# A change to a kernel

A Trainium2 kernel in raw Bass. Each change is traced through the code before it is run; then its result is given, and at the end why.

## The inputs

From the reference program:

~~~python
kernel_name = 'mk_xattn_seq_d4_seqx_r8_687a22'
~~~

The reference program's inputs, by name, type and shape:

~~~text
x: float32 [4, 256, 256]
ctx_2048: float32 [4, 64, 256]
mask_BxS2_ik0: int32 [4, 64]
mask_BxS2_bf1: bool [4, 64]
L0_xattn_q_w: float32 [256, 256]
L0_xattn_q_b: float32 [256]
L0_xattn_kv_w: float32 [256, 512]
L0_xattn_kv_b: float32 [512]
L0_xattn_out_w: float32 [256, 256]
L0_xattn_out_b: float32 [256]
L0_xattn_postnorm_w: float32 [256]
L0_xattn_mlp_w1: float32 [256, 1024]
L0_xattn_mlp_b1: float32 [1024]
L0_xattn_mlp_w2: float32 [1024, 256]
L0_xattn_mlp_b2: float32 [256]
L1_xattn_ln1_scale: float32 [256]
L1_xattn_ln1_offset: float32 [256]
L1_xattn_wq1: float32 [256, 2048]
L1_xattn_bq1: float32 [2048]
L1_xattn_wk1: float32 [256, 2048]
L1_xattn_bk1: float32 [2048]
L1_xattn_wv1: float32 [256, 2048]
L1_xattn_bv1: float32 [2048]
L1_xattn_wo1: float32 [2048, 256]
L1_xattn_bo1: float32 [256]
L1_xattn_bias_k1: float32 [1, 1, 16, 128]
L1_xattn_bias_v1: float32 [1, 1, 16, 128]
L1_xattn_ln2_scale: float32 [256]
L1_xattn_ln2_offset: float32 [256]
L1_xattn_wq2: float32 [256, 2048]
L1_xattn_bq2: float32 [2048]
L1_xattn_wk2: float32 [256, 2048]
L1_xattn_bk2: float32 [2048]
L1_xattn_wv2: float32 [256, 2048]
L1_xattn_bv2: float32 [2048]
L1_xattn_wo2: float32 [2048, 256]
L1_xattn_bo2: float32 [256]
L1_xattn_bias_k2: float32 [1, 1, 16, 128]
L1_xattn_bias_v2: float32 [1, 1, 16, 128]
L1_xattn_ln_mlp_scale: float32 [256]
L1_xattn_ln_mlp_offset: float32 [256]
L1_xattn_w_fc1: float32 [256, 1024]
L1_xattn_b_fc1: float32 [1024]
L1_xattn_w_fc2: float32 [1024, 256]
L1_xattn_b_fc2: float32 [256]
L2_xattn_ln1_w: float32 [256]
L2_xattn_ln1_b: float32 [256]
L2_xattn_q_w: float32 [256, 256]
L2_xattn_q_b: float32 [256]
L2_xattn_k_w: float32 [256, 256]
L2_xattn_k_b: float32 [256]
L2_xattn_v_w: float32 [256, 256]
L2_xattn_v_b: float32 [256]
L2_xattn_cproj_w: float32 [256, 256]
L2_xattn_cproj_b: float32 [256]
L2_xattn_ln2_w: float32 [256]
L2_xattn_ln2_b: float32 [256]
L2_xattn_fc_w: float32 [256, 1024]
L2_xattn_fc_b: float32 [1024]
L2_xattn_proj_w: float32 [1024, 256]
L2_xattn_proj_b: float32 [256]
L3_xattn_ln1_scale: float32 [256]
L3_xattn_ln1_offset: float32 [256]
L3_xattn_wq1: float32 [256, 2048]
L3_xattn_bq1: float32 [2048]
L3_xattn_wk1: float32 [256, 2048]
L3_xattn_bk1: float32 [2048]
L3_xattn_wv1: float32 [256, 2048]
L3_xattn_bv1: float32 [2048]
L3_xattn_wo1: float32 [2048, 256]
L3_xattn_bo1: float32 [256]
L3_xattn_bias_k1: float32 [1, 1, 16, 128]
L3_xattn_bias_v1: float32 [1, 1, 16, 128]
L3_xattn_ln2_scale: float32 [256]
L3_xattn_ln2_offset: float32 [256]
L3_xattn_wq2: float32 [256, 2048]
L3_xattn_bq2: float32 [2048]
L3_xattn_wk2: float32 [256, 2048]
L3_xattn_bk2: float32 [2048]
L3_xattn_wv2: float32 [256, 2048]
L3_xattn_bv2: float32 [2048]
L3_xattn_wo2: float32 [2048, 256]
L3_xattn_bo2: float32 [256]
L3_xattn_bias_k2: float32 [1, 1, 16, 128]
L3_xattn_bias_v2: float32 [1, 1, 16, 128]
L3_xattn_ln_mlp_scale: float32 [256]
L3_xattn_ln_mlp_offset: float32 [256]
L3_xattn_w_fc1: float32 [256, 1024]
L3_xattn_b_fc1: float32 [1024]
L3_xattn_w_fc2: float32 [1024, 256]
L3_xattn_b_fc2: float32 [256]
~~~

## The kernel

This version passes the check below. Parts that the changes do not touch are left out, as marked.

~~~python
import numpy as np
from contextlib import ExitStack
import concourse.bass as bass
from concourse import mybir
F32 = mybir.dt.float32
F32R = mybir.dt.float32r
I32 = mybir.dt.int32
U8 = mybir.dt.uint8
ACT = mybir.ActivationFunctionType
ALU = mybir.AluOpType
AX = mybir.AxisListType
P = 128
D = 256
DH = D // P
B = 4
S = 256
C = 64
TOK = B * S
TILES = TOK // P
H = 16
PAIRS = H // 2
HD = 16
HK = 128
F = 1024
FT = F // P
# ... lines 26 to 32 left out
COLS = {}
def _col(name, n):
    COLS[name] = (sum(w for _, w in COLS.values()), n)
# ... lines 36 to 38 left out
for _l in ("L1", "L3"):
    _col(f"{_l}_ln_mlp_scale", DH)
    _col(f"{_l}_ln_mlp_offset", DH)
    _col(f"{_l}_b_fc1", FT)
# ... lines 43 to 46 left out
_col("L0_mlp_b1", FT)
_col("L2_ln1_w", DH)
_col("L2_ln1_b", DH)
_col("L2_q_b", DH)
# ... lines 51 to 54 left out
_col("L2_fc_b", FT)
_col("zero", DH)
NCOLS = sum(w for _, w in COLS.values())
ROWS = ["L0_out_b", "L0_mlp_b2", "L1_b_fc2", "L2_cproj_b", "L2_proj_b", "L3_b_fc2"]
UPDATES = [("L0", TILES), ("M0", B), ("T0", TILES), ("T1", TILES), ("M1", B),
           ("L2", TILES), ("M2", B), ("T2", TILES), ("T3", TILES), ("M3", B)]
def rows_before(phase):
    n = 0
    for name, k in UPDATES:
        if name == phase:
# ... lines 65 to 67 left out
def norms_before(phase):
    n = 0
    for name, k in UPDATES[1:]:
        if name == phase:
            return n
        n += k
    return n
def build(nc, t):
    ctx = ExitStack()
    with ctx:
        def sb(name, shape, dt=F32):
            return ctx.enter_context(nc.sbuf_tensor(name, shape, dt))
        def sem(name):
            return ctx.enter_context(nc.semaphore(name))
        x = sb("x", [P, TILES, D])
        ctxT = sb("ctxT", [P, 2, DH, B * C])
        cols = sb("cols", [P, NCOLS])
        brow = sb("brow", [P, len(ROWS), D])
# ... lines 86 to 92 stand in the diff
        mask_f = sb("mask_f", [P, B * C])
        mask0 = sb("mask0", [P, B * C], F32R)
        mask2 = sb("mask2", [P, B * C], F32R)
        def overlay(name, shape, dt):
# ... lines 97 to 99 left out
        arena = sb("arena", [P, 16384])
        A = arena[:, 0:8192].rearrange("p (d g r s k) -> p d g r s k", d=DH, g=2, r=PAIRS, s=4)
        VW = arena[:, 8192:16384].rearrange("p (b r n) -> p b r n", b=B, r=PAIRS)
        oT0 = arena[:, 0:2 * 2 * DH * P].rearrange("p (k u d n) -> p k u d n", k=2, u=2, d=DH)
        kinT = arena[:, 2048:4608].rearrange("p (d b n) -> p d b n", d=DH, b=B)
        w0 = arena[:, 4608:5632].rearrange("p (w d n) -> p w d n", w=2, d=DH)
        V0 = arena[:, 5632:10752].rearrange("p (b t r c) -> p b t r c", b=B, t=VT0, r=PAIRS)
        vw0 = arena[:, 10752:11264].rearrange("p (d r e c) -> p d r e c", d=DH, r=PAIRS, e=2)
        ow0 = arena[:, 11264:11776].rearrange("p (d n) -> p d n", d=DH)
        prob0 = arena[:, 11776:11776 + 4 * 2 * KEYS0].rearrange("p (k n) -> p k n", k=4)
        x0 = arena[:, 14336:16384].rearrange("p (t n) -> p t n", t=TILES)
# ... lines 111 to 120 left out
        KC = arena[:, 9728:10752].rearrange("p (m b n) -> p m b n", m=DH, b=B)
        VC = arena[:, 11776:12800].rearrange("p (b r e c) -> p b r e c", b=B, r=PAIRS, e=2)
        ctxD = arena[:, 14912:15936].rearrange("p (d b n) -> p d b n", d=DH, b=B)
# ... lines 124 to 136 left out
        w2L = overlay("w2L", [P, FT, D], F32R)
        w2 = sb("w2", [P, FT, D])
        w1H = sb("w1H", [P, DH, F], F32R)
        w2H = sb("w2H", [P, FT, D], F32R)
# ... lines 141 to 150 left out
        neg_half = sb("neg_half", [P, 2])
# ... lines 152 to 154 left out
        pT = pT_all[:, 0:2 * 8 * P].rearrange("p (k c n) -> p k c n", k=2, c=8)
        early_slots = pT_all[:, :].rearrange("p (k n) -> p k n", k=4)
        def pT0(n):
            k = n % 8
            if k < 4:
                return early_slots[:, k, :]
            if k == 4:
# ... lines 162 to 174 stand in the diff
        hidH = arena_r[:, 5632:9728].rearrange("p (k f n) -> p k f n", k=2, f=FT)
        ps = ctx.enter_context(nc.psum_tensor("ps", [P, 8, 512], F32))
        spare_k = nc.dram_tensor("spare_k", (B, 2, 2, P, KEYS0), F32).ap()
        spare_q = nc.dram_tensor("spare_q", (B, 2, 2, P, S), F32).ap()
# ... lines 179 to 189 left out
        pool_set = sem("pool_set")
# ... lines 191 to 233 left out
        z_ready = sem("z_ready")
        zT_ps = sem("zT_ps")
# ... lines 236 to 248 left out
        pT_act = sem("pT_act")
        o_ps = sem("o_ps")
        rows_done = sem("rows_done")
        kc_clear = sem("kc_clear")
# ... lines 253 to 258 stand in the diff
        zm_ready = sem("zm_ready")
        zmT_ps = sem("zmT_ps")
        hm_ready = sem("hm_ready")
        hH_step = sem("hH_step")
# ... lines 263 to 270 left out
        def col(name, i=0, n=1):
            at = COLS[name][0] + i
            return cols[:, at:at + n]
        PASSES = ((0, 0), (0, 1), (1, 0))
        HALF = H // 2 * C
        def up_slot(l, b, f):
            if b == 0 and l > 0:
                bank, half = ((0, 1, 2, 5)[f // 2], f % 2)
            else:
                bank, half = f // 2, f % 2
            return ps[:, bank, half * 256:(half + 1) * 256]
# ... lines 282 to 301 left out
        def _(sp):
# ... lines 303 to 308 left out
            sp.dma_start(arena[:, 10752:11264].rearrange("p (d n) -> p d n", d=DH), t["vw0"]).then_inc(in_vw0, 16)
# ... lines 310 to 324 left out
            def spread0(b, m):
# ... lines 326 to 343 left out
                for block, part in enumerate((0, 0, 1)):
                    for e in range(2):
                        at = 32 * block + 16 * e
                        sp.dma_start(Q0[at:at + 16, m, :, e, :].bitcast(F32),
# ... lines 348 to 352 left out
            sp.wait_ge(pool_set, 1)
            sp.dma_start(first_q[96:97, :].bitcast(F32).rearrange("p (k n) -> p k n", n=P),
                         ones[96:97, :].unsqueeze(1).broadcast_to([1, 32, P])).then_inc(row_set, 16)
# ... lines 356 to 385 left out
        @block.gpsimd
        def _(pool):
            g = nc.gpsimd
            g.memset(ones[:, :], 1.0).then_inc(pool_set, 1)
# ... lines 390 to 405 stand in the diff
                g.tensor_tensor(dst[:, n, :], x[:, n, :], brow[:, ROWS.index(name), :], ALU.add).then_inc(xb_ready, 1)
            pool.wait_ge(in_vec, 64)
            def keys(a, heads):
                scale, shift = lnb[:, a % 2, 0, 0:D], lnb[:, a % 2, 1, 0:D]
                for h in heads:
                    n = a * H + h
                    k = n % 2
                    if h == 0:
                        pool.wait_ge(in_ln, 16 * (a + 1))
                        g.tensor_tensor(shift, shift, scale, ALU.subtract).then_inc(g_ready, 1)
# ... lines 416 to 418 left out
                    g.tensor_tensor(u[:, k, :], ring[:, n % RING, 512:768], scale, ALU.mult).then_inc(u_ready, 1)
# ... lines 420 to 424 left out
                    else:
                        pool.wait_ge(vacc_ready, n)
                        g.tensor_tensor(vacc[:, :], vacc[:, :], vpart[:, k, :], ALU.add).then_inc(vacc_ready, 1)
            def split_weights(l, j):
                c, high = j // 2, j % 2 == 0
                part = slice(c % 2 * 512, c % 2 * 512 + 512)
                two = slice(2 * (c - 4), 2 * (c - 4) + 2)
# ... lines 432 to 439 left out
                    g.tensor_copy(wH, w).then_inc(w_step, 1)
                else:
                    pool.wait_ge(w_step, 8 * l + c + 1)
                    g.tensor_tensor(wL, w, wH.bitcast(F32), ALU.subtract).then_inc(w_split, 1)
# ... lines 444 to 449 stand in the diff
                pool.wait_ge(rinv0_ready, n + 1)
                w = prob0[:, n % 4, :].rearrange("p (e c) -> p e c", e=2)
                g.tensor_tensor(w, w, rinv[:, n % 2, 0:2].unsqueeze(2).broadcast_to([P, 2, KEYS0]), ALU.mult)\
                    .then_inc(w0_pool, 1)
# ... lines 454 to 459 left out
                if n in (53, 55):
                    power("M0", (n - 53) // 2, 2)
            def first_norms(a):
                power(f"T{a}", 0, 1)
                power(f"T{a}", 1, 1)
            def tokens(a):
                for n in range(TILES):
                    k = n % 2
                    if n + 3 < TILES:
                        power(f"T{a}", n + 3, 1)
                    if n == 0:
                        pool.wait_ge(crow_ready, a + 1)
                    pool.wait_ge(z_ready, SEQ[a] * TILES + n + 1)
                    g.tensor_tensor(x[:, n, :], x[:, n, :], crow[:, :], ALU.add).then_inc(xb_ready, 1)
                    pool.wait_ge(rinv_ready, 8 * a + n + 1)
                    pm = prob[:, k, 0:HALF].rearrange("p (h c) -> p h c", c=C)
                    g.tensor_tensor(pm, pm, rinv[:, k, 0:H // 2].unsqueeze(2).broadcast_to([P, H // 2, C]), ALU.mult)\
# ... lines 477 to 480 left out
                    if a % 2 == 1 and n >= TILES - 3 and n < TILES - 1:
                        power(f"M{a}", n - (TILES - 3), 2)
            def mlp_rows(l, name):
                for b in range(B):
                    if b + 2 < B:
                        power(f"M{l}", b + 2, 2)
# ... lines 487 to 490 left out
                    for pair in range(FT // 2):
                        two = slice(2 * pair, 2 * pair + 2)
                        pool.wait_ge(hid_ready, (l * B + b) * FT + 2 * pair + 2)
                        g.tensor_tensor(hidL[:, (b + 1) % 2, two, :], hid[:, (b + 1) % 2, two, :], hidH[:, b % 2, two, :].bitcast(F32),
                                        ALU.subtract).then_inc(hidL_ready, 1)
# ... lines 496 to 501 stand in the diff
            keys(0, range(2))
            power("T0", 2, 1)
            keys(0, range(2, H))
            tokens(0)
            first_norms(1)
            keys(1, range(2))
            power("T1", 2, 1)
# ... lines 509 to 519 stand in the diff
                    for j in range(4 * n - 16, 4 * n - 12):
                        split_weights(2, j)
            power("M2", 0, 2)
            power("M2", 1, 2)
# ... lines 524 to 526 left out
            power("T2", 2, 1)
# ... lines 528 to 531 left out
            power("T3", 2, 1)
# ... lines 533 to 536 left out
        def _(pe):
            mm = nc.tensor.matmul
            def project():
                for n, (kind, i) in enumerate(JOBS):
                    if n == NJ - 1:
                        pe.wait_ge(rows_done, rows_before("L2"))
                    o = ps[:, n, :]
                    if kind == "kc":
                        for d in range(DH):
                            last = mm(o[:, 0:B * C], wp2[:, d, D + i * P:D + (i + 1) * P], ctxT[:, 0, d, :],
                                      start=(d == 0), stop=(d == 1))
                        last.then_inc(proj_ps, 1)
                    else:
                        for d in range(DH):
                            mm(o[:, 0:D], ctxD[:, d, i, :], vw2[:, 0, d, :], start=(d == 0), stop=False)
                        mm(o[:, 0:D], ones[0:1, :], bo[:, 4, :], start=False, stop=True).then_inc(proj_ps, 1)
            def turn_m(l, b):
# ... lines 554 to 557 left out
                for d in range(DH):
                    for u in range(2):
                        at = d * 256 + u * P
                        last = nc.tensor.transpose(ps[:, turn_bank(l, b), at:at + P],
                                                   z[:, k, u, d * P:(d + 1) * P], ident[:, :])
                last.then_inc(zmT_ps, 1)
            def up(l, b, fs):
                n, k = l * B + b, b % 2
                if fs[0] == 0:
                    pe.wait_ge(hs_ready, n + 1)
                    if b == 0:
                        pe.wait_ge(w_split, 8 * l + 4)
                for f in fs:
                    if b >= 1 and f % 2 == 0:
                        pe.wait_ge(hid_ready, (n - 1) * FT + f + 2)
                    block = slice(f * P, (f + 1) * P)
                    o = up_slot(l, b, f)
                    for d in range(DH):
                        mm(o, w1H[:, d, block], hH[:, k, d, :], start=(d == 0), stop=False)
                        mm(o, w1H[:, d, block], hL[:, k, d, :], start=False, stop=False)
                        last = mm(o, w1L[:, d, block], hH[:, k, d, :], start=False, stop=(d == 1))
                    last.then_inc(f1_ps, 1)
                    if f == FT // 2 - 1 and 1 <= b < B - 1:
                        turn_m(l, b + 1)
            def down(l, b):
# ... lines 583 to 587 left out
                for u in range(2):
                    at = slice(u * P, (u + 1) * P)
                    for f in range(FT):
                        if u == 0 and f % 2 == 0:
                            pe.wait_ge(hidL_ready, (n * FT + f) // 2 + 1)
# ... lines 593 to 597 left out
            def attend0():
# ... lines 599 to 607 left out
                def values_of(b, j):
                    o = v0_out(b, j)
                    if j < 2:
                        for v in range(2):
                            for d in range(DH):
                                at = C * j + v * P
# ... lines 614 to 646 left out
                def values(n):
                    pe.wait_ge(pt0_ready, n + 4)
                    if n % 16 == 0:
                        pe.wait_ge(v0_ready, 3 * (n // 16) + 3)
                    if n % 8 == 0 and n > 0:
                        pe.wait_ge(o0_ready, n // 8)
                    for c in range(VT0):
                        for i in range(n, n + 4):
                            b, r, u = step0(i)
                            at = slice(32 * (r % 4), 32 * (r % 4) + 32)
                            last = mm(ps[at, 6, u * P:(u + 1) * P], V0[:, b, c, r, :], pT0(i)[:, c * P:(c + 1) * P],
                                      start=(c == 0), stop=(c == VT0 - 1))
                    last.then_inc(pv0_ps, 1)
# ... lines 660 to 741 left out
            def turn_z(tile, n):
                k, at = tile % 2, 256 if tile == 1 else 0
                pe.wait_ge(z_ready, n + 1)
# ... lines 745 to 749 left out
                last.then_inc(zT_ps, 1)
# ... lines 751 to 781 left out
            def tokens(a, seq):
                base = seq * TILES
                pe.wait_ge(a_act, H * (a + 1))
                def constant_row():
                    pe.wait_ge(vacc_ready, H * (a + 1))
                    mm(ps[:, 6, 0:D], ones[:, :], vacc[:, :], start=True, stop=False)
                    mm(ps[:, 6, 0:D], ones[0:1, :], bo[:, a, :], start=False, stop=True).then_inc(crow_ps, 1)
                def scores(g):
# ... lines 790 to 797 left out
                    for half in range(2):
# ... lines 799 to 803 left out
                        last.then_inc(s_half if half == 0 else s_ps, 1)
# ... lines 805 to 828 left out
                for i in range(1, TILES + 1):
# ... lines 830 to 838 left out
                    elif a % 2 == 1:
                        if i == TILES - 1:
                            turn_m(a, 1)
                            pe.wait_ge(s_used, base + TILES - 1)
                            up(a, 0, range(0, 4))
                        else:
                            pe.wait_ge(s_used, base + TILES)
                            up(a, 0, range(4, FT))
# ... lines 847 to 854 left out
            def attend2(seq):
                base = seq * TILES
                def queries(g):
                    pe.wait_ge(h_ready, base + g + 1)
                    if g >= 1:
                        pe.wait_ge(s2_half, g)
                    for m in range(DH):
                        for d in range(DH):
                            last = mm(ps[:, 0, D + m * P:D + (m + 1) * P], wp2[:, d, m * P:(m + 1) * P],
                                      hT[:, g % 2, d, 0:P], start=(d == 0), stop=(d == 1))
                    last.then_inc(q_ps, 1)
                def scores(g):
                    k, b = g % 2, g // 2
                    pe.wait_ge(q_ready, g + 1)
                    if g >= 1:
                        pe.wait_ge(s_used, base + g)
                    for j in range(4):
                        at = slice(32 * j, 32 * j + 1)
                        mm(ps[:, j, 0:D], ones_r[at, :], mask2[at, b * C:(b + 1) * C].unsqueeze(1).broadcast_to([1, 4, C]),
                           start=True, stop=False)
                    for m in range(DH):
                        for j in range(4):
                            at = slice(32 * j, 32 * j + 32)
                            last = mm(ps[:, j, m * P:(m + 1) * P], qT2[at, k, m, :], KC[at, m, b, :],
# ... lines 879 to 887 left out
                    last.then_inc(pT_ps, 1)
                def values(g):
                    n, k, b = base + g, g % 2, g // 2
                    pe.wait_ge(pT_act, n + 1)
# ... lines 892 to 904 stand in the diff
                        pe.wait_ge(rows_done, rows_before("L2") + g)
                    if g < 4:
                        pe.wait_ge(h_ready, base + g + 6 if g < 3 else base + TILES)
                    else:
                        pe.wait_ge(s_used, base + TILES)
                    for d in range(DH):
                        last = mm(out2(g), oT[:, g % 2, d, :], vw2[:, 1, d, :], start=(d == 0), stop=(d == 1))
                    last.then_inc(o_ps, 1)
                def turn_z2(g):
                    if g >= 1:
                        pe.wait_ge(h_ready, base + g)
                    if g >= 6:
                        pe.wait_ge(rows_done, rows_before("L2") + g - 5)
                    pe.wait_ge(z_ready, base + g + 1)
# ... lines 919 to 921 left out
                    last.then_inc(zT_ps, 1)
                turn_z2(0)
                pe.wait_ge(in_l2, 48)
                project()
                pe.wait_ge(proj_act, 1)
                queries(0)
                turn_z2(1)
# ... lines 929 to 940 stand in the diff
                    elif i == TILES:
# ... lines 942 to 954 stand in the diff
                base = l * B
                for i in range(1, B + 1):
                    if i == 1 and l == 2:
                        up(l, i, range(0, 6))
                        pe.wait_ge(rows_done, rows_before(f"M{l}"))
                        up(l, i, range(6, FT))
                    elif i < B:
                        up(l, i, range(FT))
                    elif l % 2 == 0:
                        pe.wait_ge(hid_ready, (base + B - 1) * FT + 4)
# ... lines 965 to 984 left out
        def job_out(eng, copy, n):
            kind, i = JOBS[n]
            o = ps[:, n, :]
            if kind == "kc":
                for e in range(2):
                    last = copy(KC[:, i, :, e * C:(e + 1) * C], o[:, 0:B * C].rearrange("p (b n) -> p b n", b=B),
                                col("L2_parity", e), col("L2_k_b", 2 * e + i))
                return last
            ov = o[:, 0:D].rearrange("p (r e c) -> p r e c", r=PAIRS, e=2)
            copy(VC[0:C, i, :, 0, 0:HD], ov[0:C, :, 0, :], None, None)
            return copy(VC[C:P, i, :, 1, 0:HD], ov[C:P, :, 1, :], None, None)
        @block.scalar
        def _(act):
            a_ = nc.scalar.activation
            def copy(out, in_, scale, bias):
                if bias is None:
                    return a_(out, in_, ACT.Copy)
                return a_(out, in_, ACT.Identity, scale=scale, bias=bias)
            act.wait_ge(pool_set, 1)
            a_(mx2[:, 0, 0:1], ones[:, 0:1], ACT.Exp)
            act.wait_ge(in_vec, 64)
            def base0(t):
                m, w = t // 2 % 2, t % 2
                b, at = t // 4, slice(KEYS0, KEYS0 + S) if w else slice(0, KEYS0)
# ... lines 1009 to 1013 left out
                a_(HL[:, m, 0, at], base0_out(t), ACT.Identity,
                   bias=qb0[:, m:m + 1] if w else col("L0_k_b", m)).then_inc(base_copied, 1)
# ... lines 1016 to 1025 left out
            def exp0(n):
# ... lines 1027 to 1031 left out
                for e in range(2):
                    last = a_(prob0[:, n % 4, e * KEYS0:(e + 1) * KEYS0], ps[:, 2 * (n % 2) + e, 0:KEYS0], ACT.Exp,
                              bias=nb[:, n % 2, e:e + 1], scale=-1.0, accum_out=sm[:, n % 2, e:e + 1])
                last.then_inc(p0_ready, 1)
            def values0(half):
                b, d = half // 2, half % 2
                act.wait_ge(pv0_ps, 2 * (half + 1))
                if b >= 2 and d == 0:
                    act.wait_ge(o_ps, 2 * (b - 1))
                a_(oT0[:, b % 2, :, d, :], ps[:, 6, 0:2 * P].rearrange("p (u n) -> p u n", u=2), ACT.Identity,
                   bias=col("L0_v_b", d)).then_inc(o0_ready, 1)
            MLP = (("L0_postnorm_w", "zero", "L0_mlp_b1", ACT.Gelu_apprx_tanh),
# ... lines 1044 to 1055 left out
            def gelus(l, b, fs):
                n = l * B + b
                _, _, bias, gelu = MLP[l]
                for f in fs:
                    if f % 2 == 0:
                        act.wait_ge(f1_ps, n * FT + f + 2)
                    a_(hidH[:, b % 2, f, :], up_slot(l, b, f), gelu, bias=col(bias, f))
                    a_(hid[:, (b + 1) % 2, f, :], up_slot(l, b, f), gelu, bias=col(bias, f)).then_inc(hid_ready, 1)
                    if f == FT // 2 - 1 and 1 <= b < B - 1:
                        turned_m(l, b + 1)
# ... lines 1066 to 1092 left out
            def plus_one(n):
                at = 256 if n % TILES == 1 else 0
                act.wait_ge(zT_ps, n + (2 if n % TILES == 0 else 1))
                a_(hT[:, n % 2, :, 0:P], ps[:, 7, at:at + D].rearrange("p (d n) -> p d n", d=DH), ACT.Identity,
                   bias=ones[:, 0:1]).then_inc(h_ready, 1)
            def scaled(n, scale, offset, bank=7):
                k = n % 2
                act.wait_ge(zT_ps, n + 1)
                for d in range(DH):
                    last = a_(hT[:, k, d, 0:P], ps[:, bank, d * P:(d + 1) * P], ACT.Identity,
                              scale=col(scale, d), bias=col(offset, d))
                last.then_inc(h_ready, 1)
# ... lines 1105 to 1109 left out
            def keys(a, seq):
# ... lines 1111 to 1113 left out
                for step in range(H + 1):
                    n = a * H + step
                    k = n % 2
                    if step < H:
# ... lines 1118 to 1120 left out
                        a_(KT[:, k, 0, :], ps[:, k, 0:B * C], ACT.Identity, bias=kvd[:, 0, n:n + 1]).then_inc(k_ready, 1)
                        if n >= 2:
                            act.wait_ge(vw_ps, n - 1)
                        a_(VT[:, k, :], ps[:, k, 256:512], ACT.Identity, bias=kvd[:, 1, n:n + 1]).then_inc(v_ready, 1)
                        if n >= 2:
                            act.wait_ge(vacc_ready, n - 1)
                        a_(vpart[:, k, :], ring[:, n % RING, WO:WO + D], ACT.Copy, scale=col(f"{l}_bias_v{i}", step))\
                            .then_inc(vpart_ready, 1)
                    if step >= 1:
# ... lines 1130 to 1132 left out
                        slots = slice(0, 4, 3) if h % 2 == 0 else slice(1, 3)
                        a_(A[:, :, :, h // 2, slots, :].rearrange("p d g s k -> p (d g) s k"),
                           ps[:, 2 + k, :].rearrange("p (dg s k) -> p dg s k", dg=4, s=2), ACT.Copy).then_inc(a_act, 1)
                        act.wait_ge(vw_ps, n + 1)
                        a_(VW[C:P, 1 - h % 2:B:2, h // 2, :], ps[C:P, 4 + k, :].rearrange("p (g n) -> p g n", g=2),
                           ACT.Copy).then_inc(vw_act, 1)
# ... lines 1139 to 1141 left out
            def tokens(a, seq):
                base = seq * TILES
                scale = float(HK) ** -0.5
                def turned_p(g):
                    n, k = base + g, g % 2
                    act.wait_ge(pT_ps, n + 1)
                    for half in range(2):
                        last = a_(pT[:, k, 4 * half:4 * half + 4, :],
                                  ps[:, 3 + half, :].rearrange("p (c n) -> p c n", c=4), ACT.Copy)
                    last.then_inc(pT_act, 1)
                for g in range(TILES):
                    n, k = base + g, g % 2
                    act.wait_ge(sub_half, 8 * a + g + 1)
                    a_(prob[:, k, 0:HALF], prob[:, k, 0:HALF], ACT.Exp, scale=-scale).then_inc(e_half, 1)
                    act.wait_ge(s_used, n + 1)
                    a_(prob[:, k, HALF:H * C], prob[:, k, HALF:H * C], ACT.Exp, scale=-scale)
                    act.wait_ge(mx2_ready, 8 * a + g + 1)
                    a_(prob[:, k, H * C:PN], mx2[:, k, :], ACT.Exp, scale=-scale).then_inc(e_ready, 1)
# ... lines 1160 to 1165 left out
                if a % 2 == 1:
                    turned_m(a, 1)
                    gelus(a, 0, range(0, 4))
                turned_p(TILES - 1)
                if a % 2 == 1:
                    gelus(a, 0, range(4, FT))
# ... lines 1172 to 1183 stand in the diff
                        for half in range(2):
# ... lines 1185 to 1203 stand in the diff
            keys(1, 1)
            tokens(1, 1)
            mlp(1)
            attend2(2)
# ... lines 1208 to 1214 left out
        def _(dve):
            v = nc.vector
            steps = [0]
            def link(ins):
                steps[0] += 1
                ins.then_inc(dve_step, 1)
                dve.wait_ge(dve_step, steps[0])
            def copy(out, in_, scale, bias):
                if bias is None:
                    return v.tensor_copy(out, in_)
                return v.tensor_scalar(out, in_, scale, bias, ALU.mult, ALU.add)
            v.memset(Q0[0:96, :, :, :, :].bitcast(F32), 0.0).then_inc(q0_set, 1)
            dve.wait_ge(in_base, 32)
            v.tensor_scalar(w0[:, 1, :, :], w0[:, 1, :, :], -1.0 / HD, None, ALU.mult).then_inc(w0_scaled, 1)
            dve.wait_ge(in_vec, 64)
            v.tensor_scalar(qb0[:, :], col("L0_q_b", 0, DH), -1.0 / HD, None, ALU.mult).then_inc(w0_scaled, 1)
            at_k, at_bias = COLS["L1_bk1"][0], COLS["L1_bias_k1"][0]
            v.tensor_tensor(kvd[:, :, :].rearrange("p w n -> p (w n)"), cols[:, at_k:at_k + 8 * H],
                            cols[:, at_bias:at_bias + 8 * H], ALU.subtract).then_inc(kvd_ready, 1)
            link(v.tensor_copy(mask_f[:, :], mask_i[:, :]))
            link(v.tensor_scalar(mask0[:, :], mask_f[:, :], 0.0, -MASKED, ALU.is_equal, ALU.mult))
            link(v.tensor_copy(mask_f[:, :], mask_u[:, :]))
            v.tensor_scalar(mask2[:, :], mask_f[:, :], 0.0, MASKED, ALU.is_equal, ALU.mult).then_inc(mask_ready, 1)
            def split0(t):
                m, w = t // 2 % 2, t % 2
                at = slice(KEYS0, KEYS0 + S) if w else slice(0, KEYS0)
                dve.wait_ge(base_copied, t + 1)
                v.scalar_tensor_tensor(HL[:, m, 1, at], base0_out(t),
                                       qb0[:, m:m + 1] if w else col("L0_k_b", m), HL[:, m, 0, at].bitcast(F32),
                                       ALU.add, ALU.subtract).then_inc(hl_ready, 1)
# ... lines 1245 to 1257 left out
            def invert0(n):
# ... lines 1259 to 1262 left out
                v.reciprocal(rinv[:, k, 0:2], sm[:, k, 0:2]).then_inc(rinv0_ready, 1)
            def rows0(g):
# ... lines 1265 to 1267 left out
                v.tensor_tensor(x0[:, g, :], ps[:, bank, 256:512], x0[:, g, :], ALU.add).then_inc(rows_done, 1)
# ... lines 1269 to 1279 left out
            def mlp_spread(l, b):
# ... lines 1281 to 1283 left out
                last.then_inc(var_ready, 1)
            def mlp_z(l, b):
# ... lines 1286 to 1289 left out
                elif l >= 1:
                    dve.wait_ge(zT_ps, (1, 2, 4)[l - 1] * TILES + TILES - 1 + b)
                dve.wait_ge(rstd_ready, norms_before(f"M{l}") + b + 1)
# ... lines 1293 to 1300 left out
            for i in range(N + 3):
# ... lines 1302 to 1318 left out
                elif i in (56, 58):
                    mlp_z(0, (i - 56) // 2)
                elif i == N:
                    mlp_split(0, 0)
            def weights(a, h):
# ... lines 1324 to 1329 left out
                link(v.tensor_tensor_reduce(sq[:, :], ring[:, n % RING, 2 * D:WO], lnb[:, a % 2, 1, :], 1.0 / D, 0.0,
                                            ALU.mult, ALU.add, rho[:, k:k + 1]))
# ... lines 1332 to 1334 left out
                link(v.tensor_scalar(wq[:, k, 0, :], u[:, k, :], rho[:, k:k + 1], None, ALU.add))
                v.scalar_tensor_tensor(wq[:, k, 1, :], u[:, k, :], rho[:, k:k + 1], wq[:, k, 0, :].bitcast(F32),
                                       ALU.add, ALU.subtract).then_inc(wq_ready, 1)
            def keys_rest(a, h):
                n = a * H + h
                dve.wait_ge(v_ready, n + 1)
                v.scalar_tensor_tensor(KT[:, n % 2, 1, :], ps[:, n % 2, 0:B * C], kvd[:, 0, n:n + 1],
                                       KT[:, n % 2, 0, :].bitcast(F32), ALU.add, ALU.subtract).then_inc(k_rest, 1)
            def mlp(l):
                base = l * B
                def add(b):
                    dve.wait_ge(f2_ps, base + b + 1)
                    dve.wait_ge(xb_ready, TILES * XB_AT[f"M{l}"] + 2 * b + 2)
                    v.tensor_tensor(x[:, 2 * b:2 * b + 2, :], ps[:, 5:7, 0:D], x[:, 2 * b:2 * b + 2, :], ALU.add)\
                        .then_inc(rows_done, 1)
                mlp_split(l, 1)
                for b in range(B):
# ... lines 1352 to 1356 left out
                    if b >= 1:
                        if b + 1 < B:
                            mlp_split(l, b + 1)
                        add(b - 1)
                if l == 1:
                    dve.wait_ge(zmT_ps, base + B)
                    dve.wait_ge(rows_done, rows_before("M1") + B // 2 + 1)
                    first_z2()
                if l % 2 == 0:
                    dve.wait_ge(zmT_ps, base + B)
# ... lines 1367 to 1377 stand in the diff
                between()
                weights(a, 0)
                tile_z(f"T{a}", seq * TILES, 0)
                tile_z(f"T{a}", seq * TILES + 1, 1)
                tile_spread(2)
                keys_rest(a, 0)
            def keys(a, seq):
                for h in range(H):
                    n = a * H + h
                    k, par = n % 2, h % 2
                    if h + 1 < H:
                        weights(a, h + 1)
                        keys_rest(a, h + 1)
# ... lines 1391 to 1396 stand in the diff
                k = g % 2
                if n >= 2:
                    dve.wait_ge(zT_ps, n - 1)
                dve.wait_ge(rstd_ready, norms_before(phase) + g + 1)
                normalise(z[:, k, 0, :], x[:, g, :], k, 0, False).then_inc(z_ready, 1)
            def tokens(a, seq):
                base = seq * TILES
                def softmax(g):
                    n, k = base + g, g % 2
                    main = [ps[:, SCORES[k][half], :].rearrange("p (h c) -> p h c", c=C) for half in range(2)]
                    pm = [prob[:, k, half * HALF:(half + 1) * HALF].rearrange("p (h c) -> p h c", c=C)
                          for half in range(2)]
                    part = [slice(0, H // 2), slice(H // 2, H)]
                    def of(stats, half):
                        return stats[:, k, part[half]].unsqueeze(2).broadcast_to([P, H // 2, C])
                    for half in range(2):
                        if half == 0:
# ... lines 1414 to 1416 left out
                        link(v.tensor_reduce(mx[:, k, part[half]], main[half], AX.X, ALU.max))
                        v.scalar_tensor_tensor(pm[half], of(mx, half), 0.0, main[half], ALU.max, ALU.subtract)\
                            .then_inc(sub_half if half == 0 else s_used, 1)
# ... lines 1420 to 1426 left out
                    v.tensor_reduce(sm[:, k, part[0]], pm[0], AX.X, ALU.add)
                    dve.wait_ge(e_ready, n + 1)
                    link(v.tensor_reduce(sm[:, k, part[1]], pm[1], AX.X, ALU.add))
                    link(v.tensor_tensor(sm[:, k, :], sm[:, k, :], prob[:, k, H * C:PN], ALU.add))
                    v.reciprocal(rinv[:, k, :], sm[:, k, :]).then_inc(rinv_ready, 1)
                    dve.wait_ge(rinv_ready, 8 * a + g + 1)
                    v.tensor_tensor(pm[1], pm[1], of(rinv, 1), ALU.mult).then_inc(p_half, 1)
                def add(g):
                    dve.wait_ge(o_ps, TILES + base + g + 1)
                    dve.wait_ge(xb_ready, TILES * XB_AT[f"T{a}"] + g + 1)
                    v.tensor_tensor(x[:, g, :], ps[:, 6, 0:D], x[:, g, :], ALU.add).then_inc(rows_done, 1)
                for g in range(TILES):
                    if g + 2 < TILES:
                        tile_z(f"T{a}", base + g + 2, g + 2)
                    if g + 3 < TILES:
                        tile_spread(g + 3)
# ... lines 1443 to 1445 left out
                    elif a % 2 == 1 and g == TILES - 2:
# ... lines 1447 to 1449 left out
                    elif a % 2 == 1 and g == TILES - 1:
                        mlp_z(a, 1)
                    softmax(g)
                    if g >= 2:
                        add(g - 2)
                if a % 2 == 1:
                    add(TILES - 2)
                    add(TILES - 1)
                else:
                    first_tiles(a + 1, seq + 1, lambda: add(TILES - 2))
# ... lines 1460 to 1482 stand in the diff
                        for half in range(2):
                            two = slice(2 * half, 2 * half + 2)
                            main = ps[:, two, 0:D].rearrange("p j (m c) -> p j m c", c=C)
                            mj = mx[:, k, :].rearrange("p (j m) -> p j m", j=4)[:, two]
                            pm = prob[:, k, 0:H * C].rearrange("p (j m c) -> p j m c", j=4, c=C)[:, two]
# ... lines 1488 to 1508 stand in the diff
                    elif i == TILES - 2:
                        mlp_z(2, 0)
                        dve.wait_ge(rows_done, rows_before("L2") + 4)
                        mlp_spread(2, 1)
                    elif i == TILES - 1:
                        mlp_z(2, 1)
            XB_AT = {"M0": 1, "T0": 2, "T1": 3, "M1": 4, "L2": 5, "M2": 6, "T2": 7, "T3": 8, "M3": 9}
# ... lines 1516 to 1532 left out
def _of_parity(v):
    out = np.zeros((2, H, HD), v.dtype)
    for e in range(2):
        out[e, e::2] = v.reshape(H, HD)[e::2]
    return out.reshape(2 * DH, P).T
def _layout(i):
# ... lines 1539 to 1548 left out
    for name, (at, n) in COLS.items():
# ... lines 1550 to 1553 left out
        elif name == "L0_v_b":
            v = kvb[:, 1].reshape(n, P).T
        elif name == "L2_k_b":
            v = _of_parity(i[name])
        elif name == "L2_parity":
# ... lines 1559 to 1609 left out
~~~

## The check

Each version is built for the chip and then run in the instruction-level simulator with its race detector on. The run must end, and the outputs must be finite and agree with the reference within bounds. A version can fail by a data race, a semaphore race, a deadlock, NaN or inf, wrong values, a read of memory that it has not written, or a refusal by the build. The simulator fills memory that was never written with NaN and refuses most reads of bytes that still belong to an earlier tile.

## Change 1, to the kernel above

~~~diff
--- before.py
+++ after.py
@@ -86,7 +86,8 @@
         ident = sb("ident", [P, P])
         ones = sb("ones", [P, P])
         ones_r = sb("ones_r", [P, P], F32R)
-        sums_of = sb("sums_of", [P, 2 * HD])
+        sums_of = sb("sums_of", [P, 2, 2, 2, 8])
+        spread_of = sb("spread_of", [P, 2, 2, HD])
         qb0 = sb("qb0", [P, DH])
         mask_i = sb("mask_i", [P, B * C], I32)
         mask_u = sb("mask_u", [P, B * C], U8)
@@ -162,13 +163,18 @@
                 return arena[:, 1024:1024 + VT0 * P]
             at = 2 * 4 * KEYS0 + (k - 5) * VT0 * P
             return late_slots[:, at:at + VT0 * P]
+        stat2 = sb("stat2", [P, TILES, 6])
+        mv2 = sb("mv2", [P, TILES, 2])
+        var2 = sb("var2", [P, TILES])
+        rstd2 = sb("rstd2", [P, TILES])
         mx = sb("mx", [P, 2, H])
         mx2 = sb("mx2", [P, 2, H])
         sm = sb("sm", [P, 2, H])
         rinv = sb("rinv", [P, 2, H])
         nb = sb("nb", [P, 2, 2])
         qT2 = arena[:, 4096:4608].rearrange("p (k m n) -> p k m n", k=2, m=DH)
-        inv2 = arena[:, 4608:5120].rearrange("p (k n) -> p k n", k=2)
+        inv2 = arena[:, 4608:4736]
+        inv2_all = arena[:, 4736:4992].rearrange("p (d n) -> p d n", d=DH)
         oT = sb("oT", [P, 2, DH, P])
         hid = arena[:, 0:4096].rearrange("p (k f n) -> p k f n", k=2, f=FT)
         hidL = arena_r[:, 0:4096].rearrange("p (k f n) -> p k f n", k=2, f=FT)
@@ -253,6 +259,9 @@
         q_ps = sem("q_ps")
         q_ready = sem("q_ready")
         pv_ps = sem("pv_ps")
+        inv2_ready = sem("inv2_ready")
+        inv2_ps = sem("inv2_ps")
+        inv2_act = sem("inv2_act")
         oT_ready = sem("oT_ready")
         var_ready = sem("var_ready")
         rstd_ready = sem("rstd_ready")
@@ -390,16 +399,18 @@
             g.memset(V0, 0.0).then_inc(pool_set, 1)
             g.memset(ident[:, :], 0.0).then_inc(pool_set, 1)
             g.memset(neg_one[:, :], -1.0).then_inc(pool_set, 1)
-            g.memset(sums_of[:, :], 0.0).then_inc(pool_set, 1)
+            g.memset(sums_of[:, :, :, :, :], 0.0).then_inc(pool_set, 1)
             pool.wait_ge(pool_set, 5)
             g.affine_select(out=ident[:, :], in_=ident[:, :], compare_op=ALU.not_equal, fill=1.0,
                             base=0, pattern=[[-1, P]], channel_multiplier=1).then_inc(pool_set, 1)
             g.tensor_copy(ones_r[:, :], ones[:, :]).then_inc(pool_set, 1)
             g.memset(lnb[:, :, 1, D:D + 1], 1.0).then_inc(pool_set, 1)
-            g.memset(sums_of[0:C, 0:HD], 1.0).then_inc(pool_set, 1)
-            pool.wait_ge(pool_set, 9)
-            g.memset(sums_of[C:P, HD:2 * HD], 1.0).then_inc(pool_set, 1)
-            pool.wait_ge(pool_set, 10)
+            g.memset(sums_of[0:C, 0, 0, 0, :], 1.0).then_inc(pool_set, 1)
+            g.memset(sums_of[0:C, 1, 1, 0, :], 1.0).then_inc(pool_set, 1)
+            for m in range(2):
+                pool.wait_ge(pool_set, 10 + m)
+                g.memset(sums_of[C:P, m, m, 1, :], 1.0).then_inc(pool_set, 1)
+            pool.wait_ge(pool_set, 12)
             g.memset(neg_half[:, :], -0.5).then_inc(consts_ready, 1)
             pool.wait_ge(consts_ready, 1)
             def add_row(dst, n, name):
@@ -444,6 +455,9 @@
             def power(phase, i, width):
                 n, k = norms_before(phase) + i, i % 2
                 pool.wait_ge(var_ready, n + 1)
+                if phase == "L2":
+                    g.tensor_tensor(rstd2[:, i:i + 1], var2[:, i:i + 1], neg_half[:, 0:1], ALU.pow).then_inc(rstd_ready, 1)
+                    return
                 g.tensor_tensor(rstd[:, k, 0:width], var[:, k, 0:width], neg_half[:, 0:width], ALU.pow)\
                     .then_inc(rstd_ready, 1)
             for n in range(TILES * PAIRS):
@@ -496,6 +510,13 @@
                     if l == 1 and b == 1:
                         pool.wait_ge(rows_done, rows_before("M1"))
                         g.memset(arena[:, 11776:12800], 0.0).then_inc(kc_clear, 1)
+                        g.memset(spread_of[:, :, :, :], 0.0).then_inc(kc_clear, 1)
+                        for j in range(4):
+                            pool.wait_ge(kc_clear, 2 + j)
+                            g.affine_select(out=spread_of[:, :, :, :], in_=spread_of[:, :, :, :],
+                                            compare_op=ALU.not_equal, fill=1.0, base=-32 * j,
+                                            pattern=[[-HD, 2], [-8, 2], [0, HD]], channel_multiplier=1)\
+                                .then_inc(kc_clear, 1)
             pool.wait_ge(xb_ready, TILES)
             mlp_rows(0, "L0_mlp_b2")
             first_norms(0)
@@ -509,11 +530,11 @@
             keys(1, range(2, H))
             tokens(1)
             mlp_rows(1, "L1_b_fc2")
-            power("L2", 0, 1)
-            power("L2", 1, 1)
+            for n in range(6):
+                power("L2", n, 1)
             for n in range(TILES):
-                if n + 2 < TILES:
-                    power("L2", n + 2, 1)
+                if n < 2:
+                    power("L2", n + 6, 1)
                 pool.wait_ge(z_ready, 2 * TILES + n + 1)
                 add_row(x, n, "L2_cproj_b")
                 if n >= 4:
@@ -892,13 +913,24 @@
                     if g >= 1:
                         pe.wait_ge(oT_ready, g)
                     for m in range(DH):
-                        for w in range(2):
-                            for j in range(4):
-                                at = slice(32 * j, 32 * j + 32)
-                                what = VC[:, b, 4 * m + j, :, :].rearrange("p e c -> p (e c)") if w == 0 else sums_of[:, :]
-                                last = mm(ps[at, 4, w * D + m * P:w * D + (m + 1) * P], what, pT[:, k, 2 * j + m, :],
-                                          start=True, stop=True)
+                        for j in range(4):
+                            at = slice(32 * j, 32 * j + 32)
+                            mm(ps[at, 4, m * P:(m + 1) * P], VC[:, b, 4 * m + j, :, :].rearrange("p e c -> p (e c)"),
+                               pT[:, k, 2 * j + m, :], start=True, stop=True)
+                    for m in range(DH):
+                        for j in range(4):
+                            at = slice(32 * j, 32 * j + 32)
+                            last = mm(ps[at, 4, D:D + P], sums_of[:, m, :, :, :].rearrange("p a e t -> p (a e t)"),
+                                      pT[:, k, 2 * j + m, :], start=(m == 0), stop=(m == 1))
                     last.then_inc(pv_ps, 1)
+                def inverses(g):
+                    pe.wait_ge(inv2_ready, g + 1)
+                    for m in range(DH):
+                        for j in range(4):
+                            at = slice(32 * j, 32 * j + 32)
+                            last = mm(ps[at, 4, D + m * P:D + (m + 1) * P],
+                                      spread_of[at, m, :, :].rearrange("p e t -> p (e t)"), inv2[at, :], start=True, stop=True)
+                    last.then_inc(inv2_ps, 1)
                 def output(g):
                     pe.wait_ge(oT_ready, g + 1)
                     if g >= 1:
@@ -929,12 +961,16 @@
                 pe.wait_ge(proj_act, NJ // 2)
                 pe.wait_ge(proj_dve, NJ // 2)
                 for i in range(TILES + 3):
+                    if 3 <= i <= TILES:
+                        inverses(i - 3)
                     if i < TILES:
                         scores(i)
                     if 1 <= i <= TILES:
                         turn_p(i - 1)
                     if i + 2 < TILES:
                         turn_z2(i + 2)
+                    if i + 1 < TILES:
+                        queries(i + 1)
                     if i == TILES - 1:
                         pe.wait_ge(rows_done, rows_before("L2") + 4)
                         turn_m(2, 0)
@@ -942,13 +978,15 @@
                         turn_m(2, 1)
                     if 2 <= i <= TILES + 1:
                         values(i - 2)
-                    if i + 1 < TILES:
-                        queries(i + 1)
                     if i == TILES:
                         pe.wait_ge(s_used, base + TILES)
-                        up(2, 0, range(0, 4))
+                        up(2, 0, range(0, 2))
+                        inverses(TILES - 2)
+                        up(2, 0, range(2, 4))
                     elif i == TILES + 1:
-                        up(2, 0, range(4, FT))
+                        up(2, 0, range(4, 6))
+                        inverses(TILES - 1)
+                        up(2, 0, range(6, FT))
                     if i >= 3:
                         output(i - 3)
             def mlp(l):
@@ -1172,12 +1210,23 @@
             def attend2(seq):
                 base = seq * TILES
                 scaled(base, "L2_ln1_w", "L2_ln1_b")
-                act.wait_ge(kc_clear, 1)
+                act.wait_ge(kc_clear, 6)
                 for n in range(0, NJ, 2):
                     act.wait_ge(proj_ps, n + 1)
                     job_out(act, copy, n).then_inc(proj_act, 1)
+                def queries(g):
+                    act.wait_ge(q_ps, g + 1)
+                    for m in range(DH):
+                        last = a_(qT2[:, g % 2, m, :], ps[:, 0, D + m * P:D + (m + 1) * P], ACT.Identity, bias=col("L2_q_b", m))
+                    last.then_inc(q_ready, 1)
+                queries(0)
                 scaled(base + 1, "L2_ln1_w", "L2_ln1_b")
-                for i in range(TILES + 2):
+                for i in range(TILES + 3):
+                    if i >= 3:
+                        act.wait_ge(inv2_ps, i - 2)
+                        if i >= 4:
+                            act.wait_ge(oT_ready, i - 3)
+                        a_(inv2_all, ps[:, 4, D:2 * D].rearrange("p (d n) -> p d n", d=DH), ACT.Copy).then_inc(inv2_act, 1)
                     if 1 <= i <= TILES:
                         n, k = base + i - 1, (i - 1) % 2
                         act.wait_ge(pT_ps, n + 1)
@@ -1185,19 +1234,21 @@
                             last = a_(pT[:, k, 4 * half:4 * half + 4, :],
                                       ps[:, 5 + half, :].rearrange("p (c n) -> p c n", c=4), ACT.Copy)
                         last.then_inc(pT_act, 1)
-                    if i + 2 < TILES:
-                        scaled(base + i + 2, "L2_ln1_w", "L2_ln1_b")
+                    if i + 1 < TILES:
+                        queries(i + 1)
                     if i < TILES:
                         n, k = base + i, i % 2
                         act.wait_ge(s_used, n + 1)
                         a_(prob[:, k, 0:H * C], prob[:, k, 0:H * C], ACT.Exp, scale=float(HD) ** -0.5)\
                             .then_inc(e_ready, 1)
+                    if i + 2 < TILES:
+                        scaled(base + i + 2, "L2_ln1_w", "L2_ln1_b")
                     if i == TILES - 1:
                         turned_m(2, 0)
                     elif i == TILES:
                         turned_m(2, 1)
-                        gelus(2, 0, range(0, 4))
-                gelus(2, 0, range(4, FT))
+                    elif i > TILES:
+                        gelus(2, 0, range(4 * (i - TILES - 1), 4 * (i - TILES)))
             mlp(0)
             keys(0, 0)
             tokens(0, 0)
@@ -1367,11 +1418,12 @@
                     first_tiles(l, 3 * l // 2, lambda: None)
                 add(B - 1)
             def first_z2():
-                tile_spread(0)
-                tile_spread(1)
-                for g in range(2):
-                    tile_z("L2", 2 * TILES + g, g)
-                    tile_spread(g + 2)
+                tile_spread2(0)
+                tile_spread2(1)
+                tile_z2(0)
+                tile_z2(1)
+                for g in range(2, 6):
+                    tile_spread2(g)
             def first_tiles(a, seq, between):
                 tile_spread(0)
                 tile_spread(1)
@@ -1391,6 +1443,15 @@
                     dve.wait_ge(vw_ps, n + 1)
                     v.tensor_copy(VW[0:C, par:B:2, h // 2, :], ps[0:C, 4 + k, :].rearrange("p (g n) -> p g n", g=2))\
                         .then_inc(vw_dve, 1)
+            def tile_spread2(g):
+                link(v.bn_stats(stat2[:, g, :], x[:, g, :]))
+                link(v.bn_aggr(mv2[:, g, :], stat2[:, g, :]))
+                v.tensor_scalar(var2[:, g:g + 1], mv2[:, g, 1:2], 1e-5, None, ALU.add).then_inc(var_ready, 1)
+            def tile_z2(g):
+                dve.wait_ge(zT_ps, 2 * TILES + g - 1)
+                dve.wait_ge(rstd_ready, norms_before("L2") + g + 1)
+                v.tensor_scalar(z[:, g % 2, 0, :], x[:, g, :], mv2[:, g, 0:1], rstd2[:, g:g + 1], ALU.subtract, ALU.mult)\
+                    .then_inc(z_ready, 1)
             def tile_spread(g):
                 spread(x[:, g, :], g % 2, 0, False).then_inc(var_ready, 1)
             def tile_z(phase, n, g):
@@ -1460,23 +1521,20 @@
                     add(TILES - 1)
             def attend2(seq):
                 base = seq * TILES
-                dve.wait_ge(kc_clear, 1)
+                dve.wait_ge(kc_clear, 6)
                 for n in range(1, NJ, 2):
                     dve.wait_ge(proj_ps, n + 1)
                     job_out(dve, copy, n).then_inc(proj_dve, 1)
-                def queries(g):
-                    dve.wait_ge(q_ps, g + 1)
-                    v.tensor_tensor(qT2[:, g % 2, :, :], ps[:, 0, D:2 * D].rearrange("p (m n) -> p m n", m=DH),
-                                    col("L2_q_b", 0, DH).unsqueeze(2).broadcast_to([P, DH, P]), ALU.add)\
-                        .then_inc(q_ready, 1)
                 def values(g):
-                    dve.wait_ge(pv_ps, g + 1)
-                    link(v.reciprocal(inv2[:, g % 2, :], ps[:, 4, D:2 * D]))
-                    v.tensor_tensor(oT[:, g % 2, :, :], ps[:, 4, 0:D].rearrange("p (d n) -> p d n", d=DH),
-                                    inv2[:, g % 2, :].rearrange("p (d n) -> p d n", d=DH), ALU.mult).then_inc(oT_ready, 1)
-                tile_z("L2", base + 2, 2)
-                queries(0)
+                    dve.wait_ge(inv2_act, g + 1)
+                    v.tensor_tensor(oT[:, g % 2, :, :], ps[:, 4, 0:D].rearrange("p (d n) -> p d n", d=DH), inv2_all, ALU.mult)\
+                        .then_inc(oT_ready, 1)
+                for g in range(6, TILES):
+                    tile_spread2(g)
+                tile_z2(2)
                 for i in range(TILES + 3):
+                    if i >= TILES:
+                        values(i - 3)
                     if i < TILES:
                         k = i % 2
                         dve.wait_ge(s_ps, base + i + 1)
@@ -1488,21 +1546,20 @@
                             link(v.tensor_reduce(mj, main, AX.X, ALU.max))
                             v.tensor_tensor(pm, main, mj.unsqueeze(3).broadcast_to([P, 2, 4, C]), ALU.subtract)\
                                 .then_inc(s2_half if half == 0 else s_used, 1)
+                            if half == 0 and i >= 3:
+                                values(i - 3)
                     if i == TILES:
                         mlp_split(2, 0)
-                    if i >= 3:
-                        values(i - 3)
-                    if i + 1 < TILES:
-                        queries(i + 1)
+                    if 2 <= i < TILES + 2:
+                        dve.wait_ge(pv_ps, i - 1)
+                        v.reciprocal(inv2, ps[:, 4, D:D + P]).then_inc(inv2_ready, 1)
                     if i >= 3:
                         g = i - 3
                         dve.wait_ge(o_ps, TILES + base + g + 1)
                         dve.wait_ge(xb_ready, TILES * XB_AT["L2"] + g + 1)
                         v.tensor_tensor(x[:, g, :], out2(g), x[:, g, :], ALU.add).then_inc(rows_done, 1)
-                    if i + 4 < TILES:
-                        tile_spread(i + 4)
                     if i + 3 < TILES:
-                        tile_z("L2", base + i + 3, i + 3)
+                        tile_z2(i + 3)
                     if i == TILES - 3:
                         dve.wait_ge(rows_done, rows_before("L2") + 2)
                         mlp_spread(2, 0)
~~~

### Trace

1. The diff, hunk by hunk.
- `sums_of` becomes [P,2,2,2,8]; new `spread_of` [P,2,2,HD].
- New `stat2`, `mv2`, `var2`, `rstd2`; `inv2` is arena 4608:4736, `inv2_all` arena 4736:4992.
- New semaphores `inv2_ready`, `inv2_ps`, `inv2_act`.
- Pool: four `sums_of` memsets, `pool_set` final count 12.
- `power("L2")` uses `var2`/`rstd2`.
- Pool fills `spread_of`; `kc_clear` reaches 6.
- Pool runs six L2 powers up front, two in the loop.
- PE `values`: sums accumulate over m in `ps[at, 4, D:D+P]`; new `inverses(g)` writes `ps[at, 4, D+m*P:...]`.
- PE loop: `inverses` placed, `queries` moved before `values`, `up` split.
- ScalarE: takes over `queries`, copies `inv2_all`, `gelus` moved later.
- VectorE: `first_z2`, `tile_spread2`, `tile_z2`, reciprocal and `values` rescheduled.

2. Constants. `pool_set`: ones 1, V0 2, ident 3, neg_one 4, sums_of 5, select 6, ones_r 7, lnb 8, two memsets 9 and 10. The loop waits 10, gives 11, waits 11, gives 12. This matches the old count of 10 plus two. `kc_clear`: memsets 1, 2; selects wait 2, 3, 4, 5 and end at 6, the value both readers wait for. PE first reads `spread_of` behind `inv2_ready`, which VectorE raises after `kc_clear` 6. Closed.

3. Layout of the sums. `sums_of[p, m]` has columns a*16+e*8+t, and is 1 where a=m and e matches the partition half. Output row 32j+16m+8e+t holds the sum of chunk 2j+m, parity e. The select fills where p − 32j − 16m − 8e = 0, so `spread_of[at, m]` copies row 16m+8e to columns e*16..e*16+15. That is the layout of the old `inv2`. All 128 rows of the sum receive one real sum plus zeros, so the reciprocal is finite.

4. Accumulation in bank 4. The four m=0 matmuls have `start=True`, each in its own quadrant; the m=1 matmuls follow with `start=False`. The Trainium skill, "PSUM — Partial Sum Buffer", states that a first matmul clears bits and not data, per bank and written quadrant. No other start falls between m=0 and m=1 in a quadrant, and the value columns 0:256 keep their data. The sums are right.

5. Legality of `inverses`. With j=0..3 the operands `spread_of[at]` and `inv2[at]` start at partition 32j and so does the output: four row tiles, each with its own column tile. The Trainium skill, "PSUM — Partial Sum Buffer", warns that different row tiles cannot access one bank at once, and its measurement concerns one bank × quadrant. Here each row tile writes only its own quadrant of bank 4, for both m. The measured case is avoided; the wider wording, per bank, still covers these eight matmuls, and no wait separates them.

6. The neighbour on PE. `values` uses all 128 rows; `inverses(g)` follows it through `pv_ps` → reciprocal → `inv2_ready`. `values(g+1)` follows `inverses(g)` through `inv2_ps` → `inv2_act` → `oT_ready`, by `pe.wait_ge(oT_ready, g)`. Both directions are closed by semaphores.

7. Bank 4 across engines, tile g: PE values, VectorE reciprocal (waits `pv_ps` g+1 at i=g+2), PE inverses (waits `inv2_ready` g+1), ScalarE copy (waits `inv2_ps` i−2 = g+1), VectorE multiply (waits `inv2_act` g+1). It is one chain. `inv2` is rewritten at i=g+3 behind `pv_ps` g+2, which comes after `inverses(g)` was consumed. `inv2_all` is rewritten behind `oT_ready` i−3. `up_slot(2, 0, f)` uses banks 0, 1, 2, 5, not 4. `up(2, 1, range(0,6))` puts its products in banks 0 to 2, and bank 3 afterwards; the `turn_m(2, 2)` inside it writes bank 4, behind `zm_ready`.

8. Bank 0 with `queries` on ScalarE. ScalarE reads `ps[:, 0, D:2D]` after `q_ps` g+1. PE `queries(g)` waits `s2_half` g, so VectorE has finished reading banks 0 and 1 of tile g−1. PE `scores(g)` waits `q_ready` g+1. `queries(0)` follows `proj_act` 1. `qT2[g%2]` is rewritten after `q_ps` g+1, a matmul completing after `scores(g−2)`; the Trainium skill, "TensorE: Matmul & The Clock Gate", gives matmuls program order in start and end. Closed.

9. Deadlock, middle trip i=4. PE `inverses(1)` needs the reciprocal of VectorE trip 3, which needs PE `values(1)` of trip 3. That needs `oT_ready` 1 from VectorE trip 3 half 0, after `s_ps` of `scores(3)` and `inv2_act` 1, which ScalarE gives at the head of trip 3. PE `queries(5)` needs `h_ready` base+6 from `scaled(base+5)` at the end of ScalarE trip 3, after the exp that needs `s_used` of VectorE trip 3. ScalarE trip 4: copy, `pT` copy, `queries(5)`, exp(4), `scaled(base+6)`. `turn_z2(6)` waits `h_ready` base+6 and `rows_done` +1, both from trip 3. `output(0)` waits `h_ready` base+6 at the end of PE trip 3; ScalarE supplies it from `turn_z2(5)`, issued earlier in that trip. No cycle.

10. Last trips. PE i=8: `inverses(5)`, `turn_p(7)`, `values(6)`, `up`, `inverses(6)`. VectorE i=8: `values(5)`, `mlp_split(2,0)`, reciprocal 6. `up` needs `hs_ready` from that split, which precedes the reciprocal. ScalarE i=9: copy of tile 6, then `gelus` 0..3, needing `f1_ps` from PE i=8. PE i=9: `values(7)` waits `oT_ready` 7, from VectorE i=9 after that copy; `up` 4, 5; `inverses(7)`. ScalarE i=10 copies tile 7, then `gelus` 4..7. Counts reach 8 on all three new semaphores.

11. Do the delayed `gelus` collide? `up` f=6, 7 writes bank 5, which ScalarE reads for `pT` of tile 7; `values(7)` waits `pT_act` before it. `gelus` write `hidH` (5632:9728) and `hid` slot 1 (2048:4096), apart from `qT2` and `inv2`; later writes only widen the margin. `w_split` and `hs_ready` waits are unchanged.

12. Norms. `first_z2` runs after `rows_done` ≥ rows_before("M1")+3, so tiles 0..5 are added: `bn_stats` on tiles 0..5 is covered. Tiles 6, 7 are read in `attend2`, after `add(B-1)` on the same engine, with no printed `rows_done` wait. The path is indirect: `project` waits `rows_done` rows_before("L2") at n = NJ−1, and VectorE waits `proj_ps` NJ when NJ−1 is odd. Two `kc` and four value jobs suggest NJ=6, but `JOBS` is left out. Pool `add_row(x, n)` waits `z_ready` for n, raised by `tile_z2(n)` after stats of n. `var_ready` and `rstd_ready` keep order 0..7. `power("L2", 6)` precedes `add_row(0)` and waits on VectorE's `attend2` start, which needs no `xb_ready` of L2. `mv2` reads in `tile_z2` are ordered through `var_ready` → `rstd_ready`. `tile_z2(0)` waits `zT_ps` 15, as `tile_z` did with n−1.

13. The removed VectorE `queries` carried the `q_ps` wait. `tile_z2` and the adds have their own waits. `mx` is written under `link`, unchanged. SBUF grows by under 1 KiB a partition and three semaphores are added; neither total can be formed from the printed lines.

14. Weighing. No deadlock, no miscount and no wrong layout was found. The riskiest new access is the reuse of bank 4 by `inverses`: across engines it is closed by `pe.wait_ge(inv2_ready, g + 1)` and `pe.wait_ge(oT_ready, g)`, among its own row tiles only by the disjoint slices `ps[at, 4, ...]`. A bank conflict report there is possible, not certain; the unformed space total ranks below it. The forecast is a pass.

Verdict before the run: it passes the check (chance of passing: 66 in 100).

### Result

The version passed the check. It also gave the right result on a Trainium2 chip.

## Why change 1 passed

A near version failed with a data race:

~~~text
RaceCondition: Serialization hazard (Pool instruction with Q7 core 4 writing SBUF partitions 64-79 then Pool instruction with Q7 core 0 writing SBUF partitions 64-79): the earlier instruction is Pool instruction #13 and engine Pool is only synchronized with Pool instructions through #9 when the current instruction issues; two Q7 cores both reading, or both writing, the same 16 SBUF partitions at the same time can corrupt data and hang the Pool engine (seen on trn2 hardware). Make the Pool engine wait for the earlier instruction's completion before it issues the current one.
Earlier instruction:
[cut]
~~~

From that version to this one:

~~~diff
--- before.py
+++ after.py
@@ -406,6 +406,8 @@
             g.tensor_copy(ones_r[:, :], ones[:, :]).then_inc(pool_set, 1)
             g.memset(lnb[:, :, 1, D:D + 1], 1.0).then_inc(pool_set, 1)
+            g.memset(sums_of[0:C, 0, 0, 0, :], 1.0).then_inc(pool_set, 1)
+            g.memset(sums_of[0:C, 1, 1, 0, :], 1.0).then_inc(pool_set, 1)
             for m in range(2):
-                g.memset(sums_of[0:C, m, m, 0, :], 1.0).then_inc(pool_set, 1)
+                pool.wait_ge(pool_set, 10 + m)
                 g.memset(sums_of[C:P, m, m, 1, :], 1.0).then_inc(pool_set, 1)
             pool.wait_ge(pool_set, 12)
@@ -960,5 +962,5 @@
                 pe.wait_ge(proj_dve, NJ // 2)
                 for i in range(TILES + 3):
-                    if i >= 3:
+                    if 3 <= i <= TILES:
                         inverses(i - 3)
                     if i < TILES:
@@ -979,7 +981,11 @@
                     if i == TILES:
                         pe.wait_ge(s_used, base + TILES)
-                        up(2, 0, range(0, 4))
+                        up(2, 0, range(0, 2))
+                        inverses(TILES - 2)
+                        up(2, 0, range(2, 4))
                     elif i == TILES + 1:
-                        up(2, 0, range(4, FT))
+                        up(2, 0, range(4, 6))
+                        inverses(TILES - 1)
+                        up(2, 0, range(6, FT))
                     if i >= 3:
                         output(i - 3)
@@ -1242,6 +1248,6 @@
                     elif i == TILES:
                         turned_m(2, 1)
-                        gelus(2, 0, range(0, 4))
-                gelus(2, 0, range(4, FT))
+                    elif i > TILES:
+                        gelus(2, 0, range(4 * (i - TILES - 1), 4 * (i - TILES)))
             mlp(0)
             keys(0, 0)
~~~

The weakest place was the Pool fill of `sums_of`. The message states the rule: two Q7 cores writing the same 16 partitions at once can corrupt data and hang Pool. Cores are counted from the operand's start partition, so `sums_of[C:P, m, m, 1, :]` puts core 0 on partitions 64-79, where a memset starting at partition 0 puts core 4.

The near version issued that memset with no wait. By `pool_set`, `wait_ge(pool_set, 5)` covers the first five increments, and after it come the select, the `ones_r` copy, the `lnb` memset and the `0:C` memset, so the first `C:P` memset is the fifth. Number #13 is the earlier instruction, not this one. The `0:C` memset does not reach partitions 64-79. The earlier instruction is therefore likely `g.memset(lnb[:, :, 1, D:D + 1], 1.0)`, the last one spanning 128 partitions, or one beside it; the message cuts the name. The bytes are disjoint; the shared partitions are the hazard.

Here `pool.wait_ge(pool_set, 10 + m)` closes it: count 10 means all ten earlier incrementing instructions completed, before m=0 issues. The kernel before the change had `pool.wait_ge(pool_set, 9)` in that place, and the near version lost it. The Trainium skill, "GPSIMD Engine Reference", agrees that consecutive Pool instructions are no barrier between cores.

Bank 4 holds through `pe.wait_ge(inv2_ready, g + 1)`, `act.wait_ge(inv2_ps, i - 2)`, `dve.wait_ge(inv2_act, g + 1)` and `pe.wait_ge(oT_ready, g)`.

The trace in hindsight. Steps 6, 7, 9 and 10 decided it: the bank 4 chain closes without a cycle. Step 2 counted `pool_set` correctly to 12 but did not say what the wait at 10 prevents, so the Q7 hazard was not identified, and step 14 ranked bank 4 as riskiest. Step 12 guessed NJ=6 from left-out `JOBS`; step 13 formed no space total. The result settles the build, and the four row tiles of step 5 raised no report and gave right values on the chip.

To carry over. When Pool memsets are regrouped or looped, check each one whose operand starts at a different partition from an earlier one's: it needs a completion wait or an explicit drain covering every earlier Pool write still in flight on those partitions from a different start, even to other tensors.
